# A change to a kernel

A Trainium2 kernel in raw Bass. Each change is traced through the code before it is run; then its result is given, and at the end why.

## The inputs

From the reference program:

~~~python
kernel_name = 'mk_xattn_ffn_d1_seqx_r2_7e6635'
~~~

The reference program's inputs, by name, type and shape:

~~~text
x: float32 [8, 512, 512]
ctx_1024: float32 [8, 77, 512]
mask_BxS_ff1: float32 [8, 512]
mask_BxS2_ik0: int32 [8, 77]
L0_xattn_Ws: float32 [512, 512]
L0_xattn_W: float32 [512, 512]
L0_xattn_w: float32 [512, 1]
L0_xattn_b: float32 [1, 512]
L0_xattn_Wcw: float32 [1, 512]
L0_xattn_bcw: float32 [1]
L0_xattn_Wcb: float32 [1, 512]
L0_xattn_bcb: float32 [1]
L0_ffn_gate_w: float32 [8, 512]
L0_ffn_gate_b: float32 [8]
L0_ffn_w1: float32 [8, 512, 2048]
L0_ffn_b1: float32 [8, 2048]
L0_ffn_w2: float32 [8, 2048, 512]
L0_ffn_b2: float32 [8, 512]
~~~

## The kernel

This version passes the check below. Parts that the changes do not touch are left out, as marked.

~~~python
import concourse.bass as bass
from concourse import mybir
from contextlib import ExitStack
def xattn_moe_kernel(nc, x, ctx, mask, Ws, W, w, b, Wcw, bcw, Wcb, bcb, gate_w, gate_b, w1, b1, w2, b2, out):
    fp32 = mybir.dt.float32
    i32 = mybir.dt.int32
    u32 = mybir.dt.uint32
    ALU = mybir.AluOpType
    ACT = mybir.ActivationFunctionType
    X = mybir.AxisListType.X
    ds = bass.ds
    P = 128
    B, S, D = x.shape
    T = ctx.shape[1]
    E, _, FF = w1.shape
    DC = D // P
    NI = S // P
    NF = FF // P
    TOK = B * S
    CAP = -(-5 * TOK // (4 * E))
    NS = CAP // P
    assert NS * P == CAP and NF % 8 == 0 and B % 2 == 0
    G = 4
    NG = -(-T // G)
    TP = NG * G
    HB_ = B // 2
    EPS = 1e-5
    NEG = 1e30
    BIG = 1.0e6
    MAGIC = 1597463007.0
    PAY = D + 4
    QF = 4
    NU = NF // QF
    CA = 3 * P
    CB = CAP - CA
    buf = nc.dram_tensor("dispatched", (E * CAP, PAY), fp32, kind="Internal").ap()
    out_rows = out.rearrange("b s d -> (b s) d")
    st = ExitStack()
    with st:
        def sb(name, shape, dt=fp32):
            return st.enter_context(nc.sbuf_tensor(name, shape, dt))
        def sem(name):
            return st.enter_context(nc.semaphore(name))
        area1 = sb("area1", [P, G * DC * S])
        area2 = sb("area2", [P, 2 * DC * S])
        area3 = sb("area3", [P, 4 * NI * D])
        Ws_sb = area1[:, 0:DC * D].rearrange("p (c e) -> p c e", c=DC)
        ctx_sb = area1[0:T, DC * D:DC * D + B * D].rearrange("p (b d) -> p b d", b=B)
        perm = area1[0:T, DC * D + B * D:DC * D + B * D + B * T].rearrange("p (b t) -> p b t", b=B)
        wc_wide = area1[:, DC * D + B * D + B * T:DC * D + B * D + B * T + 2 * DC * P].rearrange(
            "p (m c q) -> p m c q", m=2, c=DC)
        h_ring = area1[:, :].rearrange("p (t c f) -> p t c f", t=G, c=DC)
        xT = area1[:, 0:2 * DC * CAP].rearrange("p (k c n) -> p k c n", k=2, c=DC)
        y_out = area1[:, 2 * DC * CAP:2 * DC * CAP + NS * D].rearrange("p (s d) -> p s d", s=NS)
        ctxT = area2[:, 0:DC * B * T].rearrange("p (c b t) -> p c b t", c=DC, b=B)
        maskw = area2[0:T, DC * B * T:DC * B * T + B * P].rearrange("p (b q) -> p b q", b=B)
        h2 = area2[:, 0:NI * D].rearrange("p (i d) -> p i d", i=NI)
        h2T = area2[:, NI * D:2 * NI * D].rearrange("p (c f) -> p c f", c=DC)
        x_sb = [area3[:, k * NI * D:(k + 1) * NI * D].rearrange("p (i d) -> p i d", i=NI) for k in (0, 1)]
        xn = [area3[:, (2 + k) * NI * D:(3 + k) * NI * D].rearrange("p (i d) -> p i d", i=NI) for k in (0, 1)]
        xin = area3[:, 0:2 * NS * PAY].rearrange("p (k s d) -> p k s d", k=2, s=NS)
        hx = area3[:, 2 * NS * PAY:2 * NS * PAY + NS * D].rearrange("p (s d) -> p s d", s=NS)
        W_sb = sb("W_sb", [P, DC, D])
        xnT = sb("xnT", [P, DC, S])
        featT = sb("featT", [P, DC, S])
        txtT = sb("txtT", [P, DC, B, TP])
        partial = sb("partial", [P, 2, S])
        rho_rows = sb("rho_rows", [G, S])
        pay = [sb(f"pay{k}", [P, NI, PAY]) for k in (0, 1)]
        slot_idx = [sb(f"slot_idx{k}", [P, NI], u32) for k in (0, 1)]
        bias_row = sb("bias_row", [P, B, T])
        cw_row = sb("cw_row", [P, B, T])
        cb_row = sb("cb_row", [P, B, T])
        z = sb("z", [P, NI, T])
        zs = sb("zs", [P, NI, T])
        prob = sb("prob", [P, NI, T])
        pw = sb("pw", [P, 2, NI, T])
        w1q = [sb(f"w1q{k}", [P, DC, QF * P]) for k in (0, 1)]
        w2q = [sb(f"w2q{k}", [P, QF, D]) for k in (0, 1)]
        hA = [sb(f"hA{k}", [P, CA]) for k in (0, 1)]
        hB = [sb(f"hB{k}", [P, CB]) for k in (0, 1)]
        b2row = sb("b2row", [1, 2, D])
        b1rows = sb("b1rows", [E * NF, P])
        b1T = sb("b1T", [P, E * NF])
        blank = sb("blank", [P, PAY])
        ident = sb("ident", [P, P])
        triu = sb("triu", [P, P])
        ones = sb("ones", [P, P])
# ... lines 89 to 127 left out
        run = sb("run", [P, NI + 1, E])
        cume = sb("cume", [P, 2, NI, E])
        pos = sb("pos", [P, 4, NI])
        out_idx = sb("out_idx", [P, NS], u32)
        PS = st.enter_context(nc.psum_tensor("PS", [P, 8, 512], fp32))
# ... lines 133 to 136 left out
        bankY = PS[:, 0:NS, :]
        bankHA, bankHB, bankX = PS[:, 5, :], PS[:, 6, :], PS[:, 7, :]
        s_const = sem("const_built")
# ... lines 140 to 177 left out
        s_yfree = sem("expert_buffer_written_out")
        s_w = [sem(f"weight_unit_loaded_{k}") for k in (0, 1)]
        s_b2 = sem("b2_loaded")
        s_xin = sem("expert_rows_loaded")
        s_hx = sem("expert_rows_normalised")
        s_xf = sem("bankX_filled")
        s_xe = sem("bankX_read")
        s_upA = sem("hidden_A_in_psum")
        s_upB = sem("hidden_B_in_psum")
        s_hA = sem("hidden_A_ready")
        s_hB = sem("hidden_B_ready")
        s_dnA = sem("hidden_A_used")
        s_dnB = sem("hidden_B_used")
        s_yr = sem("expert_output_read")
        s_oidx = sem("token_numbers_ready")
        s_yo = sem("expert_rows_written")
        def z_half(rows, hf):
            return rows[:, hf * HB_:(hf + 1) * HB_, :].rearrange("p b t -> p (b t)")
        PRE_FILLS = B + 2 + 4 + 2 * DC + 2
        EPI_STEPS = 39
        LN_STEPS = 13
        def wait_apart(engine, semaphore, value):
            value = value if isinstance(value, int) else engine.to_reg(value)
            engine.wait_ge(s_const, 1)
            engine.wait_ge(semaphore, value)
        block = st.enter_context(nc.Block())
        @block.sync
        def _(sp):
            sp.dma_start(mask_i[:, :], mask.rearrange("b t -> t b"), allow_slow_non_contiguous=True).then_inc(s_ld, 16)
            sp.dma_start(ctx_sb, ctx.rearrange("b t d -> t b d")).then_inc(s_ld, 16)
            for k in (0, 1):
                sp.dma_start(x_sb[k], x[k].rearrange("(i p) d -> p i d", p=P)).then_inc(s_x[k], 16)
            sp.dma_start(Ws_sb, Ws.rearrange("(c p) e -> p c e", p=P)).then_inc(s_ld, 16)
            sp.dma_start(W_sb[:, :, :], W.rearrange("(c p) e -> p c e", p=P)).then_inc(s_ldW, 16)
            def load_unit(j, k, e, q):
                sp.dma_start(w1q[k][:, :, :], w1[e, :, :].rearrange("(c p) f -> p c f", p=P)
                             [:, :, q * QF * P:(q + 1) * QF * P]).then_inc(s_w[k], 16)
                sp.dma_start(w2q[k][:, :, :], w2[e, :, :].rearrange("(g p) d -> p g d", p=P)
                             [:, q * QF:(q + 1) * QF, :]).then_inc(s_w[k], 16)
            def batch(bb, k, last):
                sp.wait_ge(s_x2, bb + 1)
                if not last:
                    sp.dma_start(x_sb[k], x[bb + 2].rearrange("(i p) d -> p i d", p=P)).then_inc(s_x[k], 16)
                sp.dma_start(out[bb].rearrange("(i p) d -> p i d", p=P), pay[k][:, :, 0:D]).then_inc(s_store[k], 16)
            load_unit(0, 0, 0, 0)
            load_unit(1, 1, 0, 1)
            with sp.Fori(0, HB_ - 1) as i:
                for k in (0, 1):
                    batch(2 * i + k, k, False)
            for k in (0, 1):
                batch(B - 2 + k, k, True)
            def load_rows(e, kk):
                sp.dma_start(xin[:, kk, :, :] if isinstance(kk, int) else xin[:, ds(kk, 1), :, :].rearrange("p k s d -> p (k s) d"),
                             buf[ds(e * CAP, CAP), :].rearrange("(s p) d -> p s d", p=P)).then_inc(s_xin, 16)
            def load_b2(e, kk):
                sp.dma_start(b2row[0:1, ds(kk, 1), :].rearrange("p k d -> p (k d)"), b2[ds(e, 1), :]).then_inc(s_b2, 16)
            sp.wait_ge(s_slot, B)
            sp.wait_ge(s_scat, B * NI * 16)
            load_rows(0, 0)
            load_b2(0, 0)
            def expert(e, last):
                for q in range(NU):
                    j = e * NU + q + 2
                    if last and q >= NU - 2:
                        break
                    sp.wait_ge(s_dnB, (e * NU + q + 1) * QF + 2)
                    if q < NU - 2:
                        load_unit_dyn(e, q + 2, q % 2)
                    else:
                        load_unit_dyn(e + 1, q + 2 - NU, q % 2)
                    if q == 0 and not last:
                        sp.wait_ge(s_yr, e * NS + 1)
                        load_rows(e + 1, (e + 1) % 2)
                        load_b2(e + 1, (e + 1) % 2)
            def load_unit_dyn(e, q, k):
                sp.dma_start(w1q[k][:, :, :], w1[ds(e, 1), :, q * QF * P:(q + 1) * QF * P]
                             .rearrange("e (c p) f -> p (e c) f", p=P)).then_inc(s_w[k], 16)
                sp.dma_start(w2q[k][:, :, :], w2[ds(e, 1), q * QF * P:(q + 1) * QF * P, :]
                             .rearrange("e (g p) d -> p (e g) d", p=P)).then_inc(s_w[k], 16)
            with sp.Fori(0, E - 1) as e:
                expert(e, False)
            expert(E - 1, True)
            for k in (0, 1):
                sp.wait_ge(s_store[k], HB_ * 16 + 16)
            sp.wait_ge(s_yo, E * NS * 16)
            sp.wait_ge(s_blank, 16)
        @block.gpsimd
        def _(pool):
# ... lines 266 to 279 left out
            pool.iota(ebase[:, :], pattern=[[CAP, E]], base=0, channel_multiplier=0,
                      allow_small_or_imprecise_dtypes=True).then_inc(s_const, 1)
            pool.iota(tokid[:, :], pattern=[[P, NI]], base=0, channel_multiplier=1,
                      allow_small_or_imprecise_dtypes=True).then_inc(s_const, 1)
            pool.wait_ge(s_const, 12)
            pool.affine_select(out=ident[:, :], in_=ident[:, :], compare_op=ALU.not_equal, fill=1.0,
# ... lines 286 to 288 left out
            pool.affine_select(out=onesel[:, :, :], in_=onesel[:, :, :], compare_op=ALU.not_equal, fill=1.0,
                               base=0, pattern=[[1, G], [-1, G]], channel_multiplier=0).then_inc(s_const, 1)
            pool.memset(blank[:, PAY - 1:PAY], BIG).then_inc(s_const, 1)
            pool.wait_ge(s_const, 16)
            pool.dma_start(buf.rearrange("(s p) d -> p s d", p=P),
# ... lines 294 to 299 left out
            def batch(bb, k):
                wait_apart(pool, s_slot, bb + 1)
                for i in range(NI):
                    pool.indirect_dma_start(buf, bass.IndirectOffsetOnAxis(ap=slot_idx[k][:, i:i + 1], axis=0),
                                            pay[k][:, i, :], None, bounds_check=E * CAP - 1,
                                            oob_is_err=False).then_inc(s_scat, 16)
                pool.wait_ge(s_scat, (bb + 1) * NI * 16)
                pool.sem_inc(s_payfree, 1)
# ... lines 308 to 321 left out
        def _(act):
# ... lines 323 to 408 left out
            def step(j, s):
                wait_apart(act, s_upA, j + 1)
                act.wait_ge(s_dnA, j + 1)
                act.activation(hA[s % 2][:, :], bankHA[:, 0:CA], ACT.Relu,
                               bias=b1T[:, ds(j, 1)]).then_inc(s_hA, 1)
                wait_apart(act, s_upB, j + 1)
                act.wait_ge(s_dnB, j + 1)
                act.activation(hB[s % 2][:, :], bankHB[:, 0:CB], ACT.Relu,
                               bias=b1T[:, ds(j, 1)]).then_inc(s_hB, 1)
            with act.Fori(0, E * NF // 2) as j2:
                for s in (0, 1):
                    step(2 * j2 + s, s)
        @block.vector
        def _(dve):
            def wait(engine, semaphore, value):
                engine.wait_ge(semaphore, value)
            class Chain:
                def __init__(self, semaphore, base):
                    self.semaphore, self.base, self.n = semaphore, base, 0
                def link(self, ins, apart=False):
                    self.n += 1
                    ins.then_inc(self.semaphore, 1)
                    (wait_apart if apart else wait)(dve, self.semaphore, self.base + self.n)
# ... lines 432 to 434 left out
            dve.sem_inc(s_dnA, 2)
            dve.sem_inc(s_dnB, 2)
            pre = Chain(s_pre, 0)
            dve.wait_ge(s_ld, 3 * 16)
            dve.wait_ge(s_const, 16)
# ... lines 440 to 527 left out
                def key_row(r):
                    return r[:, ds(bb, 1), :].broadcast_to([P, NI, T])
# ... lines 530 to 602 left out
            def rows_of(e, kk):
                return xin[:, ds(kk, 1), :, :].rearrange("p k s d -> p (k s) d")
            def prepare(e, kk):
                dve.wait_ge(s_xin, (e + 1) * 16)
                rows = rows_of(e, kk)
                for s in range(NS):
                    dve.tensor_scalar(hx[:, s, :], rows[:, s, 0:D], rows[:, s, D:D + 1], rows[:, s, D + 1:D + 2],
                                      ALU.subtract, ALU.mult).then_inc(s_hx, 1)
                for s in range(NS):
                    dve.wait_ge(s_xf, e * NS + s + 1)
                    dve.tensor_copy(xT[:, ds(kk, 1), :, s * P:(s + 1) * P].rearrange("p k c n -> p (k c) n"),
                                    bankX.rearrange("p (c n) -> p c n", c=DC)).then_inc(s_xe, 1)
            def finish(e, kk):
                dve.wait_ge(s_yfree, e + 1)
                rows = rows_of(e, kk)
                dve.tensor_copy(out_idx[:, :], rows[:, :, D + 3]).then_inc(s_oidx, 1)
                dve.wait_ge(s_oidx, e + 1)
                for s in range(NS):
                    if s in (0, 3):
                        dve.wait_ge((s_dnA, s_dnB)[s // 3], (e + 1) * NF + 2)
                    dve.scalar_tensor_tensor(y_out[:, s, :], bankY[:, s, :], rows[:, s, D + 2:D + 3], rows[:, s, 0:D],
                                             ALU.mult, ALU.add).then_inc(s_yr, 1)
            prepare(0, 0)
            with dve.Fori(0, E - 1) as e:
                prepare(e + 1, (e + 1) % 2)
                finish(e, e % 2)
            finish(E - 1, (E - 1) % 2)
        @block.tensor
        def _(pe):
            pe.wait_ge(s_const, 16)
# ... lines 633 to 656 left out
            def keys(c, hf):
                return ctxT[:, c, hf * HB_:(hf + 1) * HB_, :].rearrange("p b t -> p (b t)")
# ... lines 659 to 683 left out
            def take(u, first=False):
                if not first:
                    pe.wait_ge(s_afree, u - 1)
# ... lines 687 to 748 left out
            def transposes(e):
                for s in range(NS):
                    pe.wait_ge(s_hx, e * NS + s + 1)
                    if not (isinstance(e, int) and e == 0 and s == 0):
                        pe.wait_ge(s_xe, e * NS + s)
                    for c in range(DC):
                        ins = pe.transpose(bankX[:, c * P:(c + 1) * P], hx[:, s, c * P:(c + 1) * P], ident[:, :])
                    ins.then_inc(s_xf, 1)
            def up(e, s, half, first=False):
                k = (s // QF) % 2
                j = e * NF + s
                if s == 0 and half == 0:
                    pe.wait_ge(s_xe, (e + 1) * NS)
                if s % QF == 0 and half == 0:
                    pe.wait_ge(s_w[k], (e * (NU // 2) + s // QF // 2 + 1) * 32)
                dst, full, lo, n = ((bankHA, s_upA, 0, CA), (bankHB, s_upB, CA, CB))[half]
                if not first:
                    pe.wait_ge((s_hA, s_hB)[half], j)
                kk = e % 2
                for c in range(DC):
                    rhs = xT[:, ds(kk, 1), c, lo:lo + n].rearrange("p k n -> p (k n)")
                    ins = pe.matmul(dst[:, 0:n], w1q[k][:, c, (s % QF) * P:(s % QF + 1) * P], rhs,
                                    start=(c == 0), stop=(c == DC - 1))
                ins.then_inc(full, 1)
            def down(e, s, half):
                j = e * NF + s
                k = (s // QF) % 2
                pe.wait_ge((s_hA, s_hB)[half], j + 1)
                src, tiles, used = ((hA, range(0, 3), s_dnA), (hB, range(3, NS), s_dnB))[half]
                for m, tile in enumerate(tiles):
                    ins = pe.matmul(bankY[:, tile, :], src[s % 2][:, m * P:(m + 1) * P], w2q[k][:, s % QF, :],
                                    start=False, stop=(s == NF - 1))
                ins.then_inc(used, 1)
            def expert(e, last):
                wait_apart(pe, s_b2, (e + 1) * 16)
                pe.wait_ge(s_yr, e * NS + 1)
                for tile in range(NS):
                    pe.matmul(bankY[:, tile, :], ones[0:1, :],
                              b2row[0:1, ds(e % 2, 1), :].rearrange("p k d -> p (k d)"), start=True, stop=False)
                for s in range(NF):
                    if s == NF // 2 and not last:
                        transposes(e + 1)
                    for half in (0, 1):
                        if s < NF - 1:
                            up(e, s + 1, half)
                        elif not last:
                            up(e + 1, 0, half)
                        down(e, s, half)
            transposes(0)
            up(0, 0, 0, True)
            up(0, 0, 1, True)
# ... lines 800 to 802 left out
_INS = ['x', 'ctx_1024', 'mask_BxS2_ik0', 'L0_xattn_Ws', 'L0_xattn_W', 'L0_xattn_w', 'L0_xattn_b', 'L0_xattn_Wcw',
        'L0_xattn_bcw', 'L0_xattn_Wcb', 'L0_xattn_bcb', 'L0_ffn_gate_w', 'L0_ffn_gate_b', 'L0_ffn_w1', 'L0_ffn_b1',
        'L0_ffn_w2', 'L0_ffn_b2']
def kernel(**inputs):
# ... lines 807 to 812 left out
    for name in _INS:
        a = _np.ascontiguousarray(inputs[name])
        arrays[f"in_{name}_dram"] = a
        args.append(nc.dram_tensor(f"in_{name}_dram", a.shape, _mybir.dt.from_np(a.dtype), kind="ExternalInput").ap())
    shape = inputs['x'].shape
    out = nc.dram_tensor("out_0_dram", shape, _mybir.dt.float32, kind="ExternalOutput").ap()
# ... lines 819 to 822 left out
~~~

## The check

Each version is built for the chip and then run in the instruction-level simulator with its race detector on. The run must end, and the outputs must be finite and agree with the reference within bounds. A version can fail by a data race, a semaphore race, a deadlock, NaN or inf, wrong values, a read of memory that it has not written, or a refusal by the build. The simulator fills memory that was never written with NaN and refuses most reads of bytes that still belong to an earlier tile. The race detector takes semaphore waits and drains, with what follows from them, as order. Queue order serves between TensorE's matmuls and transposes, except in the row-tile case below; on another engine it does not order a compute instruction's write after an earlier compute instruction's read, whatever the distance. It also counts as data races, when nothing orders them, two engines on one PSUM bank and 32-partition quadrant, reads included; two matmuls from different row tiles of one tiling mode into one bank and quadrant; and two Pool instructions in which different Q7 cores both read or both write the same 16 partitions, the cores being counted from each operand's start partition. A wait on an engine's compute instruction covers its earlier compute instructions. Most reads of SBUF or PSUM bytes last written under another tensor's name are refused, padding included.

## Change 1, to the kernel above

~~~diff
--- before.py
+++ after.py
@@ -5,6 +5,7 @@
     fp32 = mybir.dt.float32
     i32 = mybir.dt.int32
     u32 = mybir.dt.uint32
+    f32r = mybir.dt.float32r
     ALU = mybir.AluOpType
     ACT = mybir.ActivationFunctionType
     X = mybir.AxisListType.X
@@ -29,10 +30,10 @@
     BIG = 1.0e6
     MAGIC = 1597463007.0
     PAY = D + 4
-    QF = 4
+    QF = 2
     NU = NF // QF
-    CA = 3 * P
-    CB = CAP - CA
+    NW = 4
+    assert NU % 2 == 0 and NS == NW + 1 and NU >= 4
     buf = nc.dram_tensor("dispatched", (E * CAP, PAY), fp32, kind="Internal").ap()
     out_rows = out.rearrange("b s d -> (b s) d")
     st = ExitStack()
@@ -41,48 +42,15 @@
             return st.enter_context(nc.sbuf_tensor(name, shape, dt))
         def sem(name):
             return st.enter_context(nc.semaphore(name))
-        area1 = sb("area1", [P, G * DC * S])
-        area2 = sb("area2", [P, 2 * DC * S])
-        area3 = sb("area3", [P, 4 * NI * D])
-        Ws_sb = area1[:, 0:DC * D].rearrange("p (c e) -> p c e", c=DC)
-        ctx_sb = area1[0:T, DC * D:DC * D + B * D].rearrange("p (b d) -> p b d", b=B)
-        perm = area1[0:T, DC * D + B * D:DC * D + B * D + B * T].rearrange("p (b t) -> p b t", b=B)
-        wc_wide = area1[:, DC * D + B * D + B * T:DC * D + B * D + B * T + 2 * DC * P].rearrange(
-            "p (m c q) -> p m c q", m=2, c=DC)
-        h_ring = area1[:, :].rearrange("p (t c f) -> p t c f", t=G, c=DC)
-        xT = area1[:, 0:2 * DC * CAP].rearrange("p (k c n) -> p k c n", k=2, c=DC)
-        y_out = area1[:, 2 * DC * CAP:2 * DC * CAP + NS * D].rearrange("p (s d) -> p s d", s=NS)
-        ctxT = area2[:, 0:DC * B * T].rearrange("p (c b t) -> p c b t", c=DC, b=B)
-        maskw = area2[0:T, DC * B * T:DC * B * T + B * P].rearrange("p (b q) -> p b q", b=B)
-        h2 = area2[:, 0:NI * D].rearrange("p (i d) -> p i d", i=NI)
-        h2T = area2[:, NI * D:2 * NI * D].rearrange("p (c f) -> p c f", c=DC)
-        x_sb = [area3[:, k * NI * D:(k + 1) * NI * D].rearrange("p (i d) -> p i d", i=NI) for k in (0, 1)]
-        xn = [area3[:, (2 + k) * NI * D:(3 + k) * NI * D].rearrange("p (i d) -> p i d", i=NI) for k in (0, 1)]
-        xin = area3[:, 0:2 * NS * PAY].rearrange("p (k s d) -> p k s d", k=2, s=NS)
-        hx = area3[:, 2 * NS * PAY:2 * NS * PAY + NS * D].rearrange("p (s d) -> p s d", s=NS)
-        W_sb = sb("W_sb", [P, DC, D])
-        xnT = sb("xnT", [P, DC, S])
-        featT = sb("featT", [P, DC, S])
-        txtT = sb("txtT", [P, DC, B, TP])
-        partial = sb("partial", [P, 2, S])
-        rho_rows = sb("rho_rows", [G, S])
-        pay = [sb(f"pay{k}", [P, NI, PAY]) for k in (0, 1)]
+        def phase():
+            return st.enter_context(ExitStack())
+        def part(stack, name, shape, dt=fp32):
+            return stack.enter_context(nc.sbuf_tensor(name, shape, dt))[(slice(None),) * len(shape)]
+        b1T = sb("b1T", [P, E * NF])
+        tiles_ctl = sb("tiles_ctl", [1, E], i32)
+        w1s = [sb(f"w1s{k}", [P, DC, QF * P]) for k in (0, 1)]
+        w2s = [sb(f"w2s{k}", [P, QF, D]) for k in (0, 1)]
         slot_idx = [sb(f"slot_idx{k}", [P, NI], u32) for k in (0, 1)]
-        bias_row = sb("bias_row", [P, B, T])
-        cw_row = sb("cw_row", [P, B, T])
-        cb_row = sb("cb_row", [P, B, T])
-        z = sb("z", [P, NI, T])
-        zs = sb("zs", [P, NI, T])
-        prob = sb("prob", [P, NI, T])
-        pw = sb("pw", [P, 2, NI, T])
-        w1q = [sb(f"w1q{k}", [P, DC, QF * P]) for k in (0, 1)]
-        w2q = [sb(f"w2q{k}", [P, QF, D]) for k in (0, 1)]
-        hA = [sb(f"hA{k}", [P, CA]) for k in (0, 1)]
-        hB = [sb(f"hB{k}", [P, CB]) for k in (0, 1)]
-        b2row = sb("b2row", [1, 2, D])
-        b1rows = sb("b1rows", [E * NF, P])
-        b1T = sb("b1T", [P, E * NF])
-        blank = sb("blank", [P, PAY])
         ident = sb("ident", [P, P])
         triu = sb("triu", [P, P])
         ones = sb("ones", [P, P])
@@ -129,13 +97,62 @@
         cume = sb("cume", [P, 2, NI, E])
         pos = sb("pos", [P, 4, NI])
         out_idx = sb("out_idx", [P, NS], u32)
+        load_n = sb("load_n", [1, 3, E])
+        tile_edge = sb("tile_edge", [1, E, NS - 1])
+        past_tile = sb("past_tile", [1, E, NS - 1])
+        attention = phase()
+        x_sb = [part(attention, f"x_sb{k}", [P, NI, D]) for k in (0, 1)]
+        xn = [part(attention, f"xn{k}", [P, NI, D]) for k in (0, 1)]
+        W_sb = part(attention, "W_sb", [P, DC, D])
+        xnT = part(attention, "xnT", [P, DC, S])
+        featT = part(attention, "featT", [P, DC, S])
+        txtT = part(attention, "txtT", [P, DC, B, TP])
+        bias_row = part(attention, "bias_row", [P, B, T])
+        cw_row = part(attention, "cw_row", [P, B, T])
+        cb_row = part(attention, "cb_row", [P, B, T])
+        pay = [part(attention, f"pay{k}", [P, NI, PAY]) for k in (0, 1)]
+        blank = part(attention, "blank", [P, PAY])
+        prelude = phase()
+        Ws_sb = part(prelude, "Ws_sb", [P, DC, D])
+        ctx_sb = part(prelude, "ctx_sb", [T, B, D])
+        perm = part(prelude, "perm", [T, B, T])
+        wc_wide = part(prelude, "wc_wide", [P, 2, DC, P])
+        ctxT = part(prelude, "ctxT", [P, DC, B, T])
+        maskw = part(prelude, "maskw", [T, B, P])
+        b1rows = part(prelude, "b1rows", [E * NF, P])
+        prelude.close()
+        h_ring = part(attention, "h_ring", [P, G, DC, S])
+        partial = part(attention, "partial", [P, 2, S])
+        rho_rows = part(attention, "rho_rows", [G, S])
+        h2 = part(attention, "h2", [P, NI, D])
+        h2T = part(attention, "h2T", [P, DC, S])
+        z = part(attention, "z", [P, NI, T])
+        zs = part(attention, "zs", [P, NI, T])
+        prob = part(attention, "prob", [P, NI, T])
+        pw = part(attention, "pw", [P, 2, NI, T])
+        attention.close()
+        experts = phase()
+        xin = part(experts, "xin", [P, 2, NS, PAY])
+        hx = [part(experts, f"hx{k}", [P, D]) for k in (0, 1)]
+        y_out = part(experts, "y_out", [P, NS, D])
+        b2wide = part(experts, "b2wide", [P, 2, D])
+        relu_out = part(experts, "relu_out", [P, QF, CAP])
+        xh = part(experts, "xh", [P, 2, DC, CAP], f32r)
+        xl = part(experts, "xl", [P, 2, DC, CAP], f32r)
+        w1h = [part(experts, f"w1h{k}", [P, DC, QF * P], f32r) for k in (0, 1)]
+        w1l = [part(experts, f"w1l{k}", [P, DC, QF * P], f32r) for k in (0, 1)]
+        w2h = [part(experts, f"w2h{k}", [P, QF, D], f32r) for k in (0, 1)]
+        w2l = [part(experts, f"w2l{k}", [P, QF, D], f32r) for k in (0, 1)]
+        hh = [part(experts, f"hh{k}", [P, QF, CAP], f32r) for k in (0, 1)]
+        hl = [part(experts, f"hl{k}", [P, QF, CAP], f32r) for k in (0, 1)]
         PS = st.enter_context(nc.psum_tensor("PS", [P, 8, 512], fp32))
         bankA = [PS[:, 0, :], PS[:, 1, :]]
         bankR = PS[0:G, 2:4, :]
         bankT = PS[:, 4, :]
         bankL = PS[:, 5, :]
         bankY = PS[:, 0:NS, :]
-        bankHA, bankHB, bankX = PS[:, 5, :], PS[:, 6, :], PS[:, 7, :]
+        bankH = [PS[:, 5, :], PS[:, 6, :]]
+        bankH4 = PS[:, 7, :]
         s_const = sem("const_built")
         s_ld = sem("keys_and_mask_loaded")
         s_ldw = sem("small_weights_loaded")
@@ -176,23 +193,35 @@
         s_scat = sem("rows_dispatched")
         s_payfree = sem("payload_dispatched")
         s_yfree = sem("expert_buffer_written_out")
-        s_w = [sem(f"weight_unit_loaded_{k}") for k in (0, 1)]
+        s_w1 = [sem(f"w1_unit_loaded_{k}") for k in (0, 1)]
+        s_w2 = [sem(f"w2_unit_loaded_{k}") for k in (0, 1)]
+        s_w1h = sem("w1_high_parts_ready")
+        s_w2h = sem("w2_high_parts_ready")
+        s_w1l = sem("w1_split")
+        s_w2l = sem("w2_split")
         s_b2 = sem("b2_loaded")
         s_xin = sem("expert_rows_loaded")
-        s_hx = sem("expert_rows_normalised")
-        s_xf = sem("bankX_filled")
-        s_xe = sem("bankX_read")
-        s_upA = sem("hidden_A_in_psum")
-        s_upB = sem("hidden_B_in_psum")
-        s_hA = sem("hidden_A_ready")
-        s_hB = sem("hidden_B_ready")
-        s_dnA = sem("hidden_A_used")
-        s_dnB = sem("hidden_B_used")
+        s_fin = sem("tile_count_chain")
+        s_tiles = sem("slot_tiles_counted")
+        s_hx = sem("slot_tile_normalised")
+        s_xf = sem("slot_tile_transposed")
+        s_xh = sem("x_high_parts_ready")
+        s_xl = sem("x_split")
+        s_up = sem("hidden_in_psum")
+        s_hf = sem("hidden_read")
+        s_hh = sem("hidden_high_parts_ready")
+        s_hl = sem("hidden_split")
+        s_dn = sem("unit_added_to_output")
+        s_u = sem("residual_rows_ready")
         s_yr = sem("expert_output_read")
         s_oidx = sem("token_numbers_ready")
         s_yo = sem("expert_rows_written")
         def z_half(rows, hf):
             return rows[:, hf * HB_:(hf + 1) * HB_, :].rearrange("p b t -> p (b t)")
+        WIDE = NW * P
+        HP = QF + 1
+        FILLS = [s for p in range(NU // 2 - 1) for s in (p, p + 2)]
+        assert sorted(set(FILLS)) == list(range(NS))
         PRE_FILLS = B + 2 + 4 + 2 * DC + 2
         EPI_STEPS = 39
         LN_STEPS = 13
@@ -209,51 +238,51 @@
                 sp.dma_start(x_sb[k], x[k].rearrange("(i p) d -> p i d", p=P)).then_inc(s_x[k], 16)
             sp.dma_start(Ws_sb, Ws.rearrange("(c p) e -> p c e", p=P)).then_inc(s_ld, 16)
             sp.dma_start(W_sb[:, :, :], W.rearrange("(c p) e -> p c e", p=P)).then_inc(s_ldW, 16)
-            def load_unit(j, k, e, q):
-                sp.dma_start(w1q[k][:, :, :], w1[e, :, :].rearrange("(c p) f -> p c f", p=P)
-                             [:, :, q * QF * P:(q + 1) * QF * P]).then_inc(s_w[k], 16)
-                sp.dma_start(w2q[k][:, :, :], w2[e, :, :].rearrange("(g p) d -> p g d", p=P)
-                             [:, q * QF:(q + 1) * QF, :]).then_inc(s_w[k], 16)
+            def load_w1(e, i, k):
+                sp.dma_start(w1s[k][:, :, :], w1[ds(e, 1), :, ds(i * QF * P, QF * P)]
+                             .rearrange("e (c p) f -> p (e c) f", p=P)).then_inc(s_w1[k], 16)
+            def load_w2(e, i, k):
+                sp.dma_start(w2s[k][:, :, :], w2[ds(e, 1), ds(i * QF * P, QF * P), :]
+                             .rearrange("e (g p) d -> p (e g) d", p=P)).then_inc(s_w2[k], 16)
             def batch(bb, k, last):
                 sp.wait_ge(s_x2, bb + 1)
                 if not last:
                     sp.dma_start(x_sb[k], x[bb + 2].rearrange("(i p) d -> p i d", p=P)).then_inc(s_x[k], 16)
                 sp.dma_start(out[bb].rearrange("(i p) d -> p i d", p=P), pay[k][:, :, 0:D]).then_inc(s_store[k], 16)
-            load_unit(0, 0, 0, 0)
-            load_unit(1, 1, 0, 1)
+            for k in (0, 1):
+                load_w1(0, k, k)
+                load_w2(0, k, k)
             with sp.Fori(0, HB_ - 1) as i:
                 for k in (0, 1):
                     batch(2 * i + k, k, False)
             for k in (0, 1):
                 batch(B - 2 + k, k, True)
-            def load_rows(e, kk):
-                sp.dma_start(xin[:, kk, :, :] if isinstance(kk, int) else xin[:, ds(kk, 1), :, :].rearrange("p k s d -> p (k s) d"),
+            def load_rows(e):
+                sp.dma_start(xin[:, ds(e % 2, 1), :, :].rearrange("p k s d -> p (k s) d"),
                              buf[ds(e * CAP, CAP), :].rearrange("(s p) d -> p s d", p=P)).then_inc(s_xin, 16)
-            def load_b2(e, kk):
-                sp.dma_start(b2row[0:1, ds(kk, 1), :].rearrange("p k d -> p (k d)"), b2[ds(e, 1), :]).then_inc(s_b2, 16)
+                sp.dma_start(b2wide[:, ds(e % 2, 1), :].rearrange("p k d -> p (k d)"),
+                             b2[ds(e, 1), :].broadcast_to([P, D])).then_inc(s_b2, 16)
             sp.wait_ge(s_slot, B)
             sp.wait_ge(s_scat, B * NI * 16)
-            load_rows(0, 0)
-            load_b2(0, 0)
+            sp.wait_ge(s_tiles, 1)
+            load_rows(0)
             def expert(e, last):
-                for q in range(NU):
-                    j = e * NU + q + 2
-                    if last and q >= NU - 2:
-                        break
-                    sp.wait_ge(s_dnB, (e * NU + q + 1) * QF + 2)
-                    if q < NU - 2:
-                        load_unit_dyn(e, q + 2, q % 2)
-                    else:
-                        load_unit_dyn(e + 1, q + 2 - NU, q % 2)
-                    if q == 0 and not last:
-                        sp.wait_ge(s_yr, e * NS + 1)
-                        load_rows(e + 1, (e + 1) % 2)
-                        load_b2(e + 1, (e + 1) % 2)
-            def load_unit_dyn(e, q, k):
-                sp.dma_start(w1q[k][:, :, :], w1[ds(e, 1), :, q * QF * P:(q + 1) * QF * P]
-                             .rearrange("e (c p) f -> p (e c) f", p=P)).then_inc(s_w[k], 16)
-                sp.dma_start(w2q[k][:, :, :], w2[ds(e, 1), q * QF * P:(q + 1) * QF * P, :]
-                             .rearrange("e (g p) d -> p (e g) d", p=P)).then_inc(s_w[k], 16)
+                def ahead(j, i, k, e_to, i_to):
+                    sp.wait_ge(s_w1l, j + 1)
+                    load_w1(e_to, i_to, k)
+                    sp.wait_ge(s_w2l, j + 1)
+                    load_w2(e_to, i_to, k)
+                ahead(e * NU, 0, 0, e, 2)
+                if not last:
+                    sp.wait_ge(s_yr, e * NS + 1)
+                    load_rows(e + 1)
+                ahead(e * NU + 1, 1, 1, e, 3)
+                with sp.Fori(0, NU // 2 - 2) as p:
+                    for k in (0, 1):
+                        ahead(e * NU + 2 * p + 2 + k, 2 * p + 2 + k, k, e, 2 * p + 4 + k)
+                if not last:
+                    for k in (0, 1):
+                        ahead(e * NU + NU - 2 + k, NU - 2 + k, k, e + 1, k)
             with sp.Fori(0, E - 1) as e:
                 expert(e, False)
             expert(E - 1, True)
@@ -279,9 +308,11 @@
                       allow_small_or_imprecise_dtypes=True).then_inc(s_const, 1)
             pool.iota(ebase[:, :], pattern=[[CAP, E]], base=0, channel_multiplier=0,
                       allow_small_or_imprecise_dtypes=True).then_inc(s_const, 1)
+            pool.iota(tile_edge[:, :, :], pattern=[[0, E], [P, NS - 1]], base=P, channel_multiplier=0,
+                      allow_small_or_imprecise_dtypes=True).then_inc(s_const, 1)
             pool.iota(tokid[:, :], pattern=[[P, NI]], base=0, channel_multiplier=1,
                       allow_small_or_imprecise_dtypes=True).then_inc(s_const, 1)
-            pool.wait_ge(s_const, 12)
+            pool.wait_ge(s_const, 13)
             pool.affine_select(out=ident[:, :], in_=ident[:, :], compare_op=ALU.not_equal, fill=1.0,
                                base=0, pattern=[[-1, P]], channel_multiplier=1).then_inc(s_const, 1)
             pool.affine_select(out=triu[:, :], in_=ones[:, :], compare_op=ALU.is_ge, fill=0.0,
@@ -289,7 +320,7 @@
             pool.affine_select(out=onesel[:, :, :], in_=onesel[:, :, :], compare_op=ALU.not_equal, fill=1.0,
                                base=0, pattern=[[1, G], [-1, G]], channel_multiplier=0).then_inc(s_const, 1)
             pool.memset(blank[:, PAY - 1:PAY], BIG).then_inc(s_const, 1)
-            pool.wait_ge(s_const, 16)
+            pool.wait_ge(s_const, 17)
             pool.dma_start(buf.rearrange("(s p) d -> p s d", p=P),
                            blank[:, None, :].broadcast_to([P, E * NS, PAY])).then_inc(s_blank, 16)
             pool.sem_inc(s_payfree, 2)
@@ -406,18 +437,71 @@
             with act.Fori(0, B - 1) as bb:
                 batch(bb, False)
             batch(B - 1, True)
-            def step(j, s):
-                wait_apart(act, s_upA, j + 1)
-                act.wait_ge(s_dnA, j + 1)
-                act.activation(hA[s % 2][:, :], bankHA[:, 0:CA], ACT.Relu,
-                               bias=b1T[:, ds(j, 1)]).then_inc(s_hA, 1)
-                wait_apart(act, s_upB, j + 1)
-                act.wait_ge(s_dnB, j + 1)
-                act.activation(hB[s % 2][:, :], bankHB[:, 0:CB], ACT.Relu,
-                               bias=b1T[:, ds(j, 1)]).then_inc(s_hB, 1)
-            with act.Fori(0, E * NF // 2) as j2:
-                for s in (0, 1):
-                    step(2 * j2 + s, s)
+            act.wait_ge(s_tiles, 1)
+            def w1_high(j, k, n):
+                act.wait_ge(s_w1[k], (n + 1) * 16)
+                act.wait_ge(s_up, HP * j + HP)
+                act.activation(w1h[k][:, :, :], w1s[k][:, :, :], ACT.Copy).then_inc(s_w1h, 1)
+            def w2_high(j, k, n):
+                act.wait_ge(s_w2[k], (n + 1) * 16)
+                act.wait_ge(s_dn, j + 1)
+                act.activation(w2h[k][:, :, :], w2s[k][:, :, :], ACT.Copy).then_inc(s_w2h, 1)
+            def hidden(j):
+                for m in range(HP):
+                    act.wait_ge(s_hl, HP * j + m + 1)
+                    wait_apart(act, s_up, HP * (j + 2) + m + 1)
+                    for f in ([m] if m < QF else range(QF)):
+                        src, cols = (bankH[f], slice(0, WIDE)) if m < QF else                             (bankH4[:, f * P:(f + 1) * P], slice(WIDE, CAP))
+                        ins = act.activation(relu_out[:, f, cols], src, ACT.Relu, bias=b1T[:, ds(j * QF + f, 1)])
+                    ins.then_inc(s_hf, 1)
+            def x_high(fill, e, s, bank):
+                act.wait_ge(s_xf, fill + 1)
+                act.activation(xh[:, ds(e % 2, 1), :, ds(s * P, P)].rearrange("p k c n -> p (k c) n"),
+                               bankH[bank].rearrange("p (c n) -> p c n", c=DC), ACT.Copy).then_inc(s_xh, 1)
+            for n, s in enumerate(FILLS):
+                x_high(n, 0, s, n % 2)
+            w1_high(0, 0, 0)
+            def first_turn(e):
+                w1_high(e * NU + 1, 1, e * (NU // 2))
+                hidden(e * NU)
+                w2_high(e * NU, 0, e * (NU // 2))
+            def expert(e, last):
+                w1_high(e * NU + 2, 0, e * (NU // 2) + 1)
+                hidden(e * NU + 1)
+                w2_high(e * NU + 1, 1, e * (NU // 2))
+                with act.Fori(0, NU // 2 - 2) as p:
+                    j = e * NU + 2 * p + 2
+                    n = e * (NU // 2) + p + 1
+                    fill = (e + 1) * len(FILLS) + 2 * p
+                    w1_high(j + 1, 1, n)
+                    hidden(j)
+                    if not last:
+                        x_high(fill, e + 1, p, 0)
+                    w2_high(j, 0, n)
+                    if not last:
+                        x_high(fill + 1, e + 1, p + 2, 1)
+                    w1_high(j + 2, 0, n + 1)
+                    hidden(j + 1)
+                    w2_high(j + 1, 1, n)
+                j = e * NU + NU - 2
+                n = (e + 1) * (NU // 2) - 1
+                fill = (e + 2) * len(FILLS) - 2
+                w1_high(j + 1, 1, n)
+                hidden(j)
+                if not last:
+                    x_high(fill, e + 1, NU // 2 - 2, 0)
+                w2_high(j, 0, n)
+                if not last:
+                    x_high(fill + 1, e + 1, NU // 2, 1)
+                    w1_high(j + 2, 0, n + 1)
+                hidden(j + 1)
+                w2_high(j + 1, 1, n)
+                if not last:
+                    first_turn(e + 1)
+            first_turn(0)
+            with act.Fori(0, E - 1) as e:
+                expert(e, False)
+            expert(E - 1, True)
         @block.vector
         def _(dve):
             def wait(engine, semaphore, value):
@@ -432,11 +516,13 @@
             dve.sem_inc(s_rfree, 2)
             dve.sem_inc(s_hfree, G)
             dve.sem_inc(s_yr, 1)
-            dve.sem_inc(s_dnA, 2)
-            dve.sem_inc(s_dnB, 2)
+            dve.sem_inc(s_up, 2 * HP)
+            dve.sem_inc(s_hf, HP)
+            dve.sem_inc(s_hl, HP)
+            dve.sem_inc(s_dn, 2)
             pre = Chain(s_pre, 0)
             dve.wait_ge(s_ld, 3 * 16)
-            dve.wait_ge(s_const, 16)
+            dve.wait_ge(s_const, 17)
             pre.link(dve.tensor_copy(maskf[:, :], mask_i[:, :]))
             pre.link(dve.tensor_scalar(active[:, :], maskf[:, :], 0.0, None, ALU.is_gt))
             dve.wait_ge(s_preA2, 1)
@@ -600,36 +686,103 @@
             for k in (0, 1):
                 groups(B - 2 + k)
                 epilogue(HB_ - 1, k, True)
-            def rows_of(e, kk):
-                return xin[:, ds(kk, 1), :, :].rearrange("p k s d -> p (k s) d")
-            def prepare(e, kk):
+            fin = Chain(s_fin, 0)
+            fin.link(dve.tensor_copy(load_n[:, 0, :], run[0:1, NI, :]))
+            fin.link(dve.tensor_tensor(past_tile[:, :, :], load_n[:, 0, :][:, :, None].broadcast_to([1, E, NS - 1]),
+                                       tile_edge[:, :, :], ALU.is_gt))
+            fin.link(dve.tensor_reduce(load_n[:, 1, :], past_tile[:, :, :], X, ALU.add))
+            fin.link(dve.tensor_scalar(tiles_ctl[:, :], load_n[:, 1, :], 1.0, None, ALU.add))
+            fin.link(dve.memset(PS[:, :, :], 0.0))
+            dve.sem_inc(s_tiles, 1)
+            def rows_of(e):
+                return xin[:, ds(e % 2, 1), :, :].rearrange("p k s d -> p (k s) d")
+            def w1_low(j, k):
+                dve.wait_ge(s_w1h, j + 1)
+                dve.tensor_tensor(w1l[k][:, :, :], w1s[k][:, :, :], w1h[k][:, :, :].bitcast(fp32), ALU.subtract)\
+                   .then_inc(s_w1l, 1)
+            def w2_low(j, k):
+                dve.wait_ge(s_w2h, j + 1)
+                dve.tensor_tensor(w2l[k][:, :, :], w2s[k][:, :, :], w2h[k][:, :, :].bitcast(fp32), ALU.subtract)\
+                   .then_inc(s_w2l, 1)
+            def hidden(j, k):
+                for m in range(HP):
+                    part_of = (slice(None), m, slice(0, WIDE)) if m < QF else (slice(None), slice(None), slice(WIDE, CAP))
+                    src, high, low = relu_out[part_of], hh[k][part_of], hl[k][part_of]
+                    dve.wait_ge(s_dn, j + 1)
+                    dve.wait_ge(s_hf, HP * (j + 1) + m + 1)
+                    dve.tensor_copy(high, src).then_inc(s_hh, 1)
+                    dve.wait_ge(s_hh, HP * j + m + 1)
+                    dve.tensor_tensor(low, src, high.bitcast(fp32), ALU.subtract).then_inc(s_hl, 1)
+            def x_rows(fill, e, s, b):
                 dve.wait_ge(s_xin, (e + 1) * 16)
-                rows = rows_of(e, kk)
+                if fill is not None:
+                    dve.wait_ge(s_xf, fill - 1)
+                rows = rows_of(e)
+                tile = lambda a, z: rows[:, ds(s, 1), a:z].rearrange("p s d -> p (s d)")
+                dve.tensor_scalar(hx[b][:, :], tile(0, D), tile(D, D + 1), tile(D + 1, D + 2),
+                                  ALU.subtract, ALU.mult).then_inc(s_hx, 1)
+            def x_low(fill, e, s, bank):
+                dve.wait_ge(s_xh, fill + 1)
+                cols = [q[:, ds(e % 2, 1), :, ds(s * P, P)].rearrange("p k c n -> p (k c) n") for q in (xh, xl)]
+                dve.tensor_tensor(cols[1], bankH[bank].rearrange("p (c n) -> p c n", c=DC), cols[0].bitcast(fp32),
+                                  ALU.subtract).then_inc(s_xl, 1)
+            def residual(e):
+                dve.wait_ge(s_b2, (e + 1) * 16)
+                dve.wait_ge(s_yfree, e + 1)
+                rows = rows_of(e)
+                b2e = b2wide[:, ds(e % 2, 1), :].rearrange("p k d -> p (k d)")
                 for s in range(NS):
-                    dve.tensor_scalar(hx[:, s, :], rows[:, s, 0:D], rows[:, s, D:D + 1], rows[:, s, D + 1:D + 2],
-                                      ALU.subtract, ALU.mult).then_inc(s_hx, 1)
+                    dve.scalar_tensor_tensor(y_out[:, s, :], b2e, rows[:, s, D + 2:D + 3], rows[:, s, 0:D],
+                                             ALU.mult, ALU.add)
+                dve.tensor_copy(out_idx[:, :], rows[:, :, D + 3]).then_inc(s_u, 1)
+            def finish(e):
+                rows = rows_of(e)
+                dve.wait_ge(s_u, e + 1)
+                dve.wait_ge(s_dn, (e + 1) * NU + 2)
                 for s in range(NS):
-                    dve.wait_ge(s_xf, e * NS + s + 1)
-                    dve.tensor_copy(xT[:, ds(kk, 1), :, s * P:(s + 1) * P].rearrange("p k c n -> p (k c) n"),
-                                    bankX.rearrange("p (c n) -> p c n", c=DC)).then_inc(s_xe, 1)
-            def finish(e, kk):
-                dve.wait_ge(s_yfree, e + 1)
-                rows = rows_of(e, kk)
-                dve.tensor_copy(out_idx[:, :], rows[:, :, D + 3]).then_inc(s_oidx, 1)
-                dve.wait_ge(s_oidx, e + 1)
-                for s in range(NS):
-                    if s in (0, 3):
-                        dve.wait_ge((s_dnA, s_dnB)[s // 3], (e + 1) * NF + 2)
-                    dve.scalar_tensor_tensor(y_out[:, s, :], bankY[:, s, :], rows[:, s, D + 2:D + 3], rows[:, s, 0:D],
+                    dve.scalar_tensor_tensor(y_out[:, s, :], bankY[:, s, :], rows[:, s, D + 2:D + 3], y_out[:, s, :],
                                              ALU.mult, ALU.add).then_inc(s_yr, 1)
-            prepare(0, 0)
+            def first_turn(e):
+                w1_low(e * NU + 1, 1)
+                hidden(e * NU, 0)
+                w2_low(e * NU, 0)
+            def expert(e, last):
+                def pair(j, fill, p, tail):
+                    w1_low(j + 1, 1)
+                    if not last:
+                        x_rows(fill, e + 1, p, 0)
+                        x_rows(fill + 1, e + 1, p + 2, 1)
+                    hidden(j, 0)
+                    if not last:
+                        x_low(fill, e + 1, p, 0)
+                    w2_low(j, 0)
+                    if not last:
+                        x_low(fill + 1, e + 1, p + 2, 1)
+                    if not (last and tail):
+                        w1_low(j + 2, 0)
+                    hidden(j + 1, 1)
+                    w2_low(j + 1, 1)
+                w1_low(e * NU + 2, 0)
+                hidden(e * NU + 1, 1)
+                w2_low(e * NU + 1, 1)
+                with dve.Fori(0, NU // 2 - 2) as p:
+                    pair(e * NU + 2 * p + 2, (e + 1) * len(FILLS) + 2 * p, p, False)
+                pair(e * NU + NU - 2, (e + 2) * len(FILLS) - 2, NU // 2 - 2, True)
+                residual(e)
+                if not last:
+                    first_turn(e + 1)
+                finish(e)
+            for n, s in enumerate(FILLS):
+                x_rows(n if n > 1 else None, 0, s, n % 2)
+                x_low(n, 0, s, n % 2)
+            w1_low(0, 0)
+            first_turn(0)
             with dve.Fori(0, E - 1) as e:
-                prepare(e + 1, (e + 1) % 2)
-                finish(e, e % 2)
-            finish(E - 1, (E - 1) % 2)
+                expert(e, False)
+            expert(E - 1, True)
         @block.tensor
         def _(pe):
-            pe.wait_ge(s_const, 16)
+            pe.wait_ge(s_const, 17)
             pe.wait_ge(s_pre, 2)
             pe.matmul(bankT[0:T, 0:B], triu[0:T, 0:T], active[:, :], start=True, stop=True)
             pe.matmul(bankT[:, B:2 * B], ones[0:T, :], active[:, :], start=True, stop=True).then_inc(s_preA2, 1)
@@ -746,57 +899,86 @@
             batch(B - 2, 0, False)
             batch(B - 1, 1, True)
             pe.wait_ge(s_slot, B)
-            def transposes(e):
-                for s in range(NS):
-                    pe.wait_ge(s_hx, e * NS + s + 1)
-                    if not (isinstance(e, int) and e == 0 and s == 0):
-                        pe.wait_ge(s_xe, e * NS + s)
+            pe.wait_ge(s_tiles, 1)
+            def by_tiles(n, emit):
+                with pe.If(n < NW):
+                    emit(NW - 1)
+                with pe.Else():
+                    with pe.If(n < NS):
+                        emit(NW)
+                    with pe.Else():
+                        emit(NS)
+            def fill(n, b, j=None):
+                pe.wait_ge(s_hx, n + 1)
+                if j is None:
+                    if n > 1:
+                        pe.wait_ge(s_xl, n - 1)
+                else:
+                    pe.wait_ge(s_hf, HP * (j + 1) + b + 1)
+                for c in range(DC):
+                    ins = pe.transpose(bankH[b][:, c * P:(c + 1) * P], hx[b][:, c * P:(c + 1) * P], ident[:, :])
+                ins.then_inc(s_xf, 1)
+            def up(e, j, k, n, fills):
+                pe.wait_ge(s_w1l, j + 1)
+                pe.wait_ge(s_xl, fills)
+                pe.wait_ge(s_hf, HP * (j + 1))
+                def product(dst, f, a, z):
                     for c in range(DC):
-                        ins = pe.transpose(bankX[:, c * P:(c + 1) * P], hx[:, s, c * P:(c + 1) * P], ident[:, :])
-                    ins.then_inc(s_xf, 1)
-            def up(e, s, half, first=False):
-                k = (s // QF) % 2
-                j = e * NF + s
-                if s == 0 and half == 0:
-                    pe.wait_ge(s_xe, (e + 1) * NS)
-                if s % QF == 0 and half == 0:
-                    pe.wait_ge(s_w[k], (e * (NU // 2) + s // QF // 2 + 1) * 32)
-                dst, full, lo, n = ((bankHA, s_upA, 0, CA), (bankHB, s_upB, CA, CB))[half]
-                if not first:
-                    pe.wait_ge((s_hA, s_hB)[half], j)
-                kk = e % 2
-                for c in range(DC):
-                    rhs = xT[:, ds(kk, 1), c, lo:lo + n].rearrange("p k n -> p (k n)")
-                    ins = pe.matmul(dst[:, 0:n], w1q[k][:, c, (s % QF) * P:(s % QF + 1) * P], rhs,
-                                    start=(c == 0), stop=(c == DC - 1))
-                ins.then_inc(full, 1)
-            def down(e, s, half):
-                j = e * NF + s
-                k = (s // QF) % 2
-                pe.wait_ge((s_hA, s_hB)[half], j + 1)
-                src, tiles, used = ((hA, range(0, 3), s_dnA), (hB, range(3, NS), s_dnB))[half]
-                for m, tile in enumerate(tiles):
-                    ins = pe.matmul(bankY[:, tile, :], src[s % 2][:, m * P:(m + 1) * P], w2q[k][:, s % QF, :],
-                                    start=False, stop=(s == NF - 1))
-                ins.then_inc(used, 1)
+                        for m, (wt, xt) in enumerate(((w1h, xh), (w1h, xl), (w1l, xh))):
+                            ins = pe.matmul(dst, wt[k][:, c, f * P:(f + 1) * P],
+                                            xt[:, ds(e % 2, 1), c, a:z].rearrange("p k n -> p (k n)"),
+                                            start=(c == 0 and m == 0), stop=(c == DC - 1 and m == 2))
+                    return ins
+                def emit(tiles):
+                    wide = min(tiles, NW) * P
+                    for f in range(QF):
+                        product(bankH[f][:, 0:wide], f, 0, wide).then_inc(s_up, 1)
+                    if tiles > NW:
+                        for f in range(QF):
+                            ins = product(bankH4[:, f * P:(f + 1) * P], f, WIDE, CAP)
+                        ins.then_inc(s_up, 1)
+                    else:
+                        pe.matmul(bankH4[:, 0:P], w1h[k][:, 0, 0:P],
+                                  xh[:, ds(e % 2, 1), 0, WIDE:CAP].rearrange("p k n -> p (k n)"),
+                                  start=True, stop=True).then_inc(s_up, 1)
+                by_tiles(n, emit)
+            def down(j, k, n, first=False):
+                pe.wait_ge(s_w2l, j + 1)
+                pe.wait_ge(s_hl, HP * (j + 2))
+                def emit(tiles):
+                    for f in range(QF):
+                        for s in range(tiles):
+                            for m, (ht, wt) in enumerate(((hh, w2h), (hh, w2l), (hl, w2h))):
+                                ins = pe.matmul(bankY[:, s, :], ht[k][:, f, s * P:(s + 1) * P], wt[k][:, f, :],
+                                                start=(first and f == 0 and m == 0), stop=True,
+                                                skip_group_check=True)
+                    ins.then_inc(s_dn, 1)
+                by_tiles(n, emit)
             def expert(e, last):
-                wait_apart(pe, s_b2, (e + 1) * 16)
+                n = pe.value_load(tiles_ctl[0:1, ds(e, 1)], min_val=1, max_val=NS)
+                base = (e + 1) * len(FILLS)
+                up(e, e * NU + 1, 1, n, base)
                 pe.wait_ge(s_yr, e * NS + 1)
-                for tile in range(NS):
-                    pe.matmul(bankY[:, tile, :], ones[0:1, :],
-                              b2row[0:1, ds(e % 2, 1), :].rearrange("p k d -> p (k d)"), start=True, stop=False)
-                for s in range(NF):
-                    if s == NF // 2 and not last:
-                        transposes(e + 1)
-                    for half in (0, 1):
-                        if s < NF - 1:
-                            up(e, s + 1, half)
-                        elif not last:
-                            up(e + 1, 0, half)
-                        down(e, s, half)
-            transposes(0)
-            up(0, 0, 0, True)
-            up(0, 0, 1, True)
+                down(e * NU, 0, n, first=True)
+                def pair(j, b):
+                    up(e, j, 0, n, b)
+                    if not last:
+                        fill(b, 0, j)
+                    down(j - 1, 1, n)
+                    if not last:
+                        fill(b + 1, 1, j)
+                    up(e, j + 1, 1, n, base if last else b + 2)
+                    down(j, 0, n)
+                with pe.Fori(0, NU // 2 - 1) as p:
+                    pair(e * NU + 2 * p + 2, base if last else base + 2 * p)
+                if not last:
+                    n_next = pe.value_load(tiles_ctl[0:1, ds(e + 1, 1)], min_val=1, max_val=NS)
+                    up(e + 1, (e + 1) * NU, 0, n_next, base + len(FILLS))
+                down(e * NU + NU - 1, 1, n)
+            for m in range(len(FILLS)):
+                fill(m, m % 2)
+            n_first = pe.value_load(tiles_ctl[0:1, 0:1], min_val=1, max_val=NS)
+            up(0, 0, 0, n_first, len(FILLS))
             with pe.Fori(0, E - 1) as e:
                 expert(e, False)
             expert(E - 1, True)
~~~

### Trace

1. The hunks, in order.
- f32r is added; QF goes 4 to 2; NW=4 replaces CA/CB.
- area1..3 and separate tensors become named parts on stacks: prelude closes before h_ring, attention closes before experts. pay and blank move into attention.
- PSUM: bankH[0], bankH[1] (banks 5, 6) and bankH4 (7) replace bankHA/HB/X.
- Semaphores: s_w, s_upA/B, s_hA/B, s_dnA/B, s_xe go; s_w1, s_w2, s_w1h/l, s_w2h/l, s_up, s_hf, s_hh, s_hl, s_dn, s_u, s_xh, s_xl, s_fin, s_tiles come.
- SP: per-matrix loads; rows and b2 load together; b2 is broadcast to 128 partitions.
- Pool: iota tile_edge; s_const 16 becomes 17.
- ACT: high parts and Relu. DVE: tile counts, PSUM memset, low parts, residual, finish. PE: three products per matmul, If on the tile count.

2. Shapes. bankX viewed as (c n) of 512 gives D=512, DC=4; NS=5, CAP=640. The assert sorted(set(FILLS)) == range(5) needs NU//2-2+2=4, so NU=8, NF=16, FILLS=[0,2,1,3,2,4], six fills. E*NF ≤ 128 gives E ≤ 8, and CAP=640 gives TOK=512E. With S=512, NI=4.

3. Do the unit counters deadlock? DVE seeds s_up 6, s_hf 3, s_hl 3, s_dn 2, before s_tiles. up(0) waits s_hf ≥ 3, met by the seed. ACT hidden(0) waits s_up ≥ 7, 8, 9, which up(0) supplies. down(0) waits s_hl ≥ 6, the seed plus hidden(0). w1_high(2) waits s_up ≥ 9, so up(0) is done. In the middle, j=10: up waits s_hf ≥ 33, the seed plus ten units of 3. finish(0) waits s_dn ≥ 10, eight units plus 2. DVE runs first_turn(e+1) before finish(e); PE runs up(8e+8), down(8e+7), up(8e+9), then waits s_yr ≥ 5(e+1)+1 before the next first down. That order closes without a cycle.

4. Do transposes and hidden units clash on banks 5 and 6? fill(b,0,j) waits s_hf ≥ 3(j+1)+1, so ACT has read bank 5 for unit j. The next up waits s_xl ≥ b+2, after DVE's x_low. ACT's x_high comes before x_low through s_xh. Tile 2 is filled twice; fill 4 in the first set waits s_xl ≥ 3, so x_low(1) has finished with xh. This closes on s_xl.

5. Stale columns when n < 4: emit(3) leaves columns 384:512 of bankH from transposes, and ACT reads all 512. `dve.memset(PS[:, :, :], 0.0)` and the first transposes wrote them, so they are finite. Unused tiles of bankY are zero or old sums; their rows are blank with token number BIG, and the bounds check drops them. The first down has start=True per bank, clearing bits there, and each tile has its own bank.

6. f32r operands: xh, w1h, hh are written in f32r by ACT or DVE and the low parts subtract a bitcast. The Trainium skill does not say how f32r rounds on write. PSUM outputs are fp32. Nothing contradicts the code here.

7. The overlays: who last used bytes that experts reuse? Attention offsets: x_sb 0..16384, xn to 32768, W_sb to 40960, xnT to 49152, featT to 57344, then txtT 128·TP and three rows of 32T each, then pay0 and pay1, 8256 bytes each. So pay starts at about 57344+224T, between 57 KB and 86 KB for T ≤ 128. Experts, from the same base: xin 20640, hx to 24736, y_out to 34976, b2wide to 39072, relu_out to 44192, xh to 64672, xl to 85152, w1h to 93344, w1l to 101536, then more to 138400. Whatever T is, pay lies under xh, xl, w1h, w1l or w2h, all written by ACT or DVE. The low total leaves ample space.

8. Who still reads pay? SP's batch issues `sp.dma_start(out[bb]..., pay[k][:, :, 0:D]).then_inc(s_store[k], 16)`. For bb=B-2 and B-1 these are the last stores. The only printed full wait is `sp.wait_ge(s_store[k], HB_ * 16 + 16)` at the end of SP, after every expert. Between them SP waits s_slot, s_scat and s_tiles; none is raised by the store. s_scat covers Pool's scatter reads of pay, a different DMA.

9. Can another path order the store before an expert write? ACT's x_high waits s_tiles and s_xf; w1_high adds s_w1 and s_up. DVE's x_low waits s_xh. PE's fill waits s_hx and s_xl. s_hx follows s_xin, whose rows load SP issues after the store, but the skill's DMA page says two DMAs through one engine are not ordered and completion is not FIFO per issuing engine. DVE after the last epilogue is fully printed: the fin chain, memset, sem_inc, then the expert code, with no s_store wait. Pool's batch is printed too. The left-out Pool lines may wait s_store before writing out, yet expert code meets Pool only at s_yfree in residual, after the first xh and xl writes and the first weight splits. The epilogue is partly left out, but the final store needs s_x2 from that epilogue, and a wait on that store's completion there would serve nothing in the old layout, where pay had its own bytes. So ACT or DVE writes bytes that an unfinished store may be reading: a write after read that nothing orders.

10. s_b2: does each wait belong to one load? load_rows(0) issues b2(0). SP then waits s_w1l ≥ 1, s_w2l ≥ 1, and s_yr ≥ 1, already seeded, and issues b2(1) on the same semaphore. None waits on b2(0). residual(0) waits s_b2 ≥ 16 with both loads issued on that semaphore. The old code had PE's `wait_apart(pe, s_b2, (e + 1) * 16)` before the downs that released the next load; that wait is gone. This is a second fault, a semaphore race, met later, at the end of expert 0. s_xin does not share it, since w1_low(0) follows x_rows, which waited s_xin ≥ 16.

11. s_oidx is no longer raised; out_idx is covered by s_u before s_yr. Whether the left-out Pool lines wait on it is unseen.

12. Weighing: the counters and banks hold. The reuse of pay's bytes without a wait on the last stores comes first, at the opening expert writes or the first weight splits, and stands on any schedule because the detector goes by order. The shared s_b2 comes after it. The forecast is a data race between the closing output stores and the expert tensors laid over pay.

Verdict before the run: it fails with a data race (chance of passing: 9 in 100).

### Result

The version passed the check.

## Why change 1 passed

A near version failed with a data race:

~~~text
PsumBankConflict: PSUM bank conflict (core 0): Activation READ(PS) and the earlier PE WRITE(PS) both use PSUM bank 7, partitions 0-31, and nothing orders them: the earlier instruction is PE instruction #1782 and engine Activation is only synchronized with PE instructions through #1763.
Prior Instruction I-6007 :  PE Matmult out=[dt.float32@PS_set+3712:[[4096, 128], [1, 128]]] in=[dt.float32r@xh_set:R[PE_tmp_5971][[5120, 128], [1, 128]], dt.float32r@w1h0_set+640:[[1024, 128], [1, 128]]] start_tensor_calc=False stop_tensor_calc=False tile_size=(128, 128) tile_position=(0, 0) 
[cut]
~~~

From that version to this one (the hunks that bear on the fault; 4 others are left out):

~~~diff
--- before.py
+++ after.py
@@ -219,4 +219,6 @@
         def z_half(rows, hf):
             return rows[:, hf * HB_:(hf + 1) * HB_, :].rearrange("p b t -> p (b t)")
+        WIDE = NW * P
+        HP = QF + 1
         FILLS = [s for p in range(NU // 2 - 1) for s in (p, p + 2)]
         assert sorted(set(FILLS)) == list(range(NS))
@@ -446,11 +448,11 @@
                 act.activation(w2h[k][:, :, :], w2s[k][:, :, :], ACT.Copy).then_inc(s_w2h, 1)
             def hidden(j):
-                for f in range(QF):
-                    act.wait_ge(s_hl, QF * j + f + 1)
-                    wait_apart(act, s_up, QF * j + f + 5)
-                    bias = b1T[:, ds(j * QF + f, 1)]
-                    act.activation(relu_out[f][:, 0:NW * P], bankH[f], ACT.Relu, bias=bias)
-                    act.activation(relu_out[f][:, NW * P:CAP], bankH4[:, f * P:(f + 1) * P], ACT.Relu,
-                                   bias=bias).then_inc(s_hf, 1)
+                for m in range(HP):
+                    act.wait_ge(s_hl, HP * j + m + 1)
+                    wait_apart(act, s_up, HP * (j + 2) + m + 1)
+                    for f in ([m] if m < QF else range(QF)):
+                        src, cols = (bankH[f], slice(0, WIDE)) if m < QF else                             (bankH4[:, f * P:(f + 1) * P], slice(WIDE, CAP))
+                        ins = act.activation(relu_out[:, f, cols], src, ACT.Relu, bias=b1T[:, ds(j * QF + f, 1)])
+                    ins.then_inc(s_hf, 1)
             def x_high(fill, e, s, bank):
                 act.wait_ge(s_xf, fill + 1)
@@ -515,7 +517,7 @@
             dve.sem_inc(s_hfree, G)
             dve.sem_inc(s_yr, 1)
-            dve.sem_inc(s_up, 4)
-            dve.sem_inc(s_hf, 2)
-            dve.sem_inc(s_hl, 2)
+            dve.sem_inc(s_up, 2 * HP)
+            dve.sem_inc(s_hf, HP)
+            dve.sem_inc(s_hl, HP)
             dve.sem_inc(s_dn, 2)
             pre = Chain(s_pre, 0)
@@ -919,21 +922,28 @@
                 pe.wait_ge(s_w1l, j + 1)
                 pe.wait_ge(s_xl, fills)
-                pe.wait_ge(s_hf, QF * j + QF)
+                pe.wait_ge(s_hf, HP * (j + 1))
+                def product(dst, f, a, z):
+                    for c in range(DC):
+                        for m, (wt, xt) in enumerate(((w1h, xh), (w1h, xl), (w1l, xh))):
+                            ins = pe.matmul(dst, wt[k][:, c, f * P:(f + 1) * P],
+                                            xt[:, ds(e % 2, 1), c, a:z].rearrange("p k n -> p (k n)"),
+                                            start=(c == 0 and m == 0), stop=(c == DC - 1 and m == 2))
+                    return ins
                 def emit(tiles):
+                    wide = min(tiles, NW) * P
                     for f in range(QF):
-                        dsts = [(bankH[f][:, 0:min(tiles, NW) * P], 0, min(tiles, NW) * P)]
-                        if tiles > NW:
-                            dsts.append((bankH4[:, f * P:(f + 1) * P], NW * P, CAP))
-                        for dst, a, z in dsts:
-                            for c in range(DC):
-                                for m, (wt, xt) in enumerate(((w1h, xh), (w1h, xl), (w1l, xh))):
-                                    ins = pe.matmul(dst, wt[k][:, c, f * P:(f + 1) * P],
-                                                    xt[:, ds(e % 2, 1), c, a:z].rearrange("p k n -> p (k n)"),
-                                                    start=(c == 0 and m == 0), stop=(c == DC - 1 and m == 2))
+                        product(bankH[f][:, 0:wide], f, 0, wide).then_inc(s_up, 1)
+                    if tiles > NW:
+                        for f in range(QF):
+                            ins = product(bankH4[:, f * P:(f + 1) * P], f, WIDE, CAP)
                         ins.then_inc(s_up, 1)
+                    else:
+                        pe.matmul(bankH4[:, 0:P], w1h[k][:, 0, 0:P],
+                                  xh[:, ds(e % 2, 1), 0, WIDE:CAP].rearrange("p k n -> p (k n)"),
+                                  start=True, stop=True).then_inc(s_up, 1)
                 by_tiles(n, emit)
             def down(j, k, n, first=False):
                 pe.wait_ge(s_w2l, j + 1)
-                pe.wait_ge(s_hl, QF * j + QF + 2)
+                pe.wait_ge(s_hl, HP * (j + 2))
                 def emit(tiles):
                     for f in range(QF):
~~~

The easiest place to break is PSUM bank 7, where both hidden blocks of a unit keep their fifth slot tile. The deciding rule is in the check and in the Trainium skill's PSUM page: two engines must not touch one bank and quadrant unordered, even at different columns.

In the near version each `f` wrote `bankH[f]`, then its slice of `bankH4`, and raised `s_up`. With the seed of 4, `wait_apart(act, s_up, QF * j + f + 5)` at f=0 asked for the first block only. ACT then read `bankH4[:, 0:P]` while PE wrote the slice for f=1. The message shows that write: 3712 = 7·512 + 128, and `w1h0_set+640` = 2·256 + 128, so c=2, f=1. The conflict is with an Activation read of bank 7.

Here `HP = QF + 1`. Both wide products raise `s_up` first; both slices in bank 7 are filled next and raise the third count. With the seed of 6, `wait_apart(act, s_up, HP * (j + 2) + m + 1)` at m=2 needs all three, and only then is `bankH4` read. In the other direction `pe.wait_ge(s_hf, HP * (j + 1))` holds the next `up` until bank 7 has been read. With four tiles or fewer a dummy matmul supplies the third count.

The trace in hindsight. Step 9 went wrong: "a write after read that nothing orders". The first expert writes by ACT and DVE all follow `dve.wait_ge(s_xin, (e + 1) * 16)`, directly or through `s_hx`, `s_xf` and `s_xh`, and SP issues `load_rows(0)` after the last stores. Both are DMAs of 128 partitions on SP's queue, spread over the same 16 rings, and within one ring a later packet's write comes after an earlier packet's read. So the full count of `load_rows(0)` also shows that the stores have read `pay`. Step 9 took the lack of FIFO completion for a lack of order on their reads. A wait in a left-out line is not excluded.

Step 10's `s_b2` sharing stands in this version: two loads can be in flight on one semaphore. The checker accepted it, so step 10's forecast of a semaphore race was false for the check; the skill page warns of it.

The 5120 and 1024 strides are confirmed by the message.

Step 12 said "the counters and banks hold", but step 4 visited banks 5 and 6 only. Bank 7's two slices sharing a bank was never tested. Its forecast of a data race rested on step 9 and was false with it.

To carry over. When two blocks share a PSUM bank and quadrant, check that the reader's count covers every matmul into that bank that is not held until after the read, not only those into its own columns. For a missing DMA wait, judge what the checker counts as order and the chip's completion order separately.
